# A change to a kernel

A Trainium2 kernel in raw Bass. Each change is traced through the code before it is run; then its result is given, and at the end why.

## The inputs

From the reference program:

~~~python
kernel_name = 'mk_dlrm_tower_d1_rec_r8_ea4f64'
~~~

The reference program's inputs, by name, type and shape:

~~~text
dense_ctx: float32 [1024, 16]
ids: int32 [1024, 32]
tbl_0: float32 [1000, 16]
tbl_1: float32 [12500, 16]
tbl_2: float32 [125000, 16]
tbl_3: float32 [12500, 16]
tbl_4: float32 [125000, 16]
tbl_5: float32 [1250, 16]
tbl_6: float32 [1000, 16]
tbl_7: float32 [1000, 16]
tbl_8: float32 [1250, 16]
tbl_9: float32 [125000, 16]
tbl_10: float32 [1000, 16]
tbl_11: float32 [12500, 16]
tbl_12: float32 [125000, 16]
tbl_13: float32 [125000, 16]
tbl_14: float32 [1000, 16]
tbl_15: float32 [1250, 16]
tbl_16: float32 [125000, 16]
tbl_17: float32 [12500, 16]
tbl_18: float32 [125000, 16]
tbl_19: float32 [12500, 16]
tbl_20: float32 [1000, 16]
tbl_21: float32 [12500, 16]
tbl_22: float32 [125000, 16]
tbl_23: float32 [125000, 16]
tbl_24: float32 [125000, 16]
tbl_25: float32 [1000, 16]
tbl_26: float32 [125000, 16]
tbl_27: float32 [1000, 16]
tbl_28: float32 [1250, 16]
tbl_29: float32 [1000, 16]
tbl_30: float32 [125000, 16]
tbl_31: float32 [12500, 16]
W_top1: float32 [208, 512]
b_top1: float32 [512]
W_top2: float32 [512, 256]
b_top2: float32 [256]
W_top3: float32 [256, 1]
L0_rec_W0: float32 [32, 32, 64]
L0_rec_W1: float32 [32, 64, 64]
L0_rec_W2: float32 [32, 64, 64]
~~~

## The kernel

This version passes the check below.

~~~python
from contextlib import ExitStack
import concourse.bass as bass
from concourse import mybir
F32 = mybir.dt.float32
I32 = mybir.dt.int32
U32 = mybir.dt.uint32
ALU = mybir.AluOpType
RELU = mybir.ActivationFunctionType.Relu
SQUARE = mybir.ActivationFunctionType.Square
AX_X = mybir.AxisListType.X
B, M, D = 1024, 32, 16
K = 64
Q = 4
CHUNK = 512
PAIR = 2 * CHUNK
NP = B * D // PAIR
BP = PAIR // D
BC = CHUNK // D
GPP = BP // Q
T = M // Q
ST = 4
XT = 2
QB = 2
RING = 4
POOL_RING = 2
M_BUFS = 3
POOL_FROM = 2
F1, F2 = 512, 256
NCTX = 16
SLOTS = [(1, 0)]
for _p in range(1, NP):
    SLOTS += [(1, _p), (2, _p - 1)]
SLOTS += [(2, NP - 1)]
NS = len(SLOTS)
SLOT_OF = {s: i for i, s in enumerate(SLOTS)}
def v0_units(i):
    return 3 if i >= POOL_FROM else 4
UNIT_BASE = [0]
for _i in range(NS):
    UNIT_BASE.append(UNIT_BASE[-1] + v0_units(_i) + 4)
POOL_SEQ = [("x", 2)]
for _i in range(POOL_FROM, NS):
    POOL_SEQ.append(("u", _i))
    if SLOTS[_i][0] == 1 and SLOTS[_i][1] + 1 < NP:
        POOL_SEQ.append(("x", SLOTS[_i][1] + 1))
POOL_AT = {s: i for i, s in enumerate(POOL_SEQ)}
def build(nc, ids, limits, tables, wa, wb, wd, sel, selt, w1, w2, wt1, bt1, wt2, bt2, wt3, dense, out):
    ctx = ExitStack()
    with ctx:
        def sb(name, shape, dt=F32):
            return ctx.enter_context(nc.sbuf_tensor(name, shape, dt))
        def pb(name, shape):
            return ctx.enter_context(nc.psum_tensor(name, shape, F32))
        def sem(name):
            return ctx.enter_context(nc.semaphore(name))
        x0_dram = nc.dram_tensor("x0_scratch", [NP, 2 * M, PAIR], F32).ap()
        ids_sb = sb("ids_sb", [128, NP * GPP], I32)
        lim_sb = sb("lim_sb", [128, 2])
        rows_sb = sb("rows_sb", [128, NP * GPP], U32)
        gath = [sb(f"gath{i}", [128, GPP, D]) for i in range(2)]
        x0c = [sb(f"x0c{i}", [2 * M, CHUNK]) for i in range(2)]
        x_rep = sb("x_rep", [128, PAIR])
        x_rot = sb("x_rot", [128, XT, PAIR])
        xsq = sb("xsq", [2 * M, CHUNK])
        sums_sq = sb("sums_sq", [128, QB, PAIR])
        m_rep = sb("m_rep", [128, M_BUFS * T, PAIR])
        wa_sb = sb("wa_sb", [128, ST, K])
        wb_sb = sb("wb_sb", [128, ST, K])
        w0_sb = sb("w0_sb", [128, ST, K])
        wd_sb = sb("wd_sb", [2 * M, K])
        wdiag_sb = sb("wdiag_sb", [2 * M, K])
        sel_sb = sb("sel_sb", [2 * M, QB, 128])
        selt_sb = sb("selt_sb", [128, QB, 2 * M])
        w_sb = [None, sb("w1_sb", [128, 2, T, K]), sb("w2_sb", [128, 2, T, K])]
        b1_sb = sb("b1_sb", [128, F1 // 128])
        b2_sb = sb("b2_sb", [128, F2 // 128])
        wt3_sb = sb("wt3_sb", [128, F2 // 128])
        state = [sb(f"state{l}", [128, CHUNK]) for l in range(3)]
        z_sb = [sb(f"z{l}_sb", [128, NP, BC]) for l in range(3)]
        xb = [sb(f"xb{i}", [128, PAIR]) for i in range(2)]
        prod = sb("prod", [128, RING, 2, PAIR])
        prod_pool = sb("prod_pool", [128, POOL_RING, 2, PAIR])
        spare = (NP - 3) % M_BUFS * T
        z01 = m_rep[:, spare, :]
        z2c = m_rep[0:K + NCTX, spare + 1, :]
        wt2_sb = m_rep[:, spare + 2, :].rearrange("p (c f) -> p c f", f=F2)
        wt1a = m_rep[:, spare + 3, 0:F1]
        wt1b = m_rep[0:K + NCTX, spare + 3, F1:2 * F1]
        h1 = prod[:, 0:2, :, :].rearrange("p a b c -> p (a b) c")
        h2 = prod[:, 2, :, :]
        y_sb = prod[0:1, 3, 0, :]
        rep = [pb(f"rep{v}", [128, PAIR]) for v in range(2)]
        acc1 = pb("acc1", [128, CHUNK])
        acc2 = pb("acc2", [128, CHUNK])
        pair_sum = pb("pair_sum", [128, PAIR])
        acc0 = pair_sum[:, 0:CHUNK]
        acc_of = [acc0, acc1, acc2]
        top = [rep[0][:, 0:CHUNK], rep[0][:, CHUNK:PAIR], rep[1][:, 0:CHUNK], rep[1][:, CHUNK:PAIR]]
        ids_in = sem("ids_in")
        w0_in = sem("w0_in")
        w1_in = sem("w1_in")
        w2_in = sem("w2_in")
        top_in = sem("top_in")
        rows_ready = sem("rows_ready")
        w0_summed = sem("w0_summed")
        w0_ready = sem("w0_ready")
        diag_summed = sem("diag_summed")
        diag_ready = sem("diag_ready")
        gathered = [sem(f"gathered{i}") for i in range(2)]
        x0_stored = sem("x0_stored")
        x0c_in = [sem(f"x0c_in{i}") for i in range(2)]
        x_in = sem("x_in")
        m_in = [[sem(f"m_in{i}_{j}") for j in range(T // 2)] for i in range(M_BUFS)]
        sums_ready = sem("sums_ready")
        sq_ready = sem("sq_ready")
        sq_used = sem("sq_used")
        xsq_ready = sem("xsq_ready")
        first_x = sem("first_x")
        first_rep = sem("first_rep")
        l0_done = sem("l0_done")
        rep0_ready = sem("rep0_ready")
        rep1_ready = sem("rep1_ready")
        xb_ready = sem("xb_ready")
        unit_ready = sem("unit_ready")
        unit_used = sem("unit_used")
        pool_ready = sem("pool_ready")
        pool_used = sem("pool_used")
        state_ready = [sem(f"state_ready{l}") for l in range(3)]
        z_ready = [sem(f"z_ready{l}") for l in range(3)]
        z_in = [sem(f"z_in{i}") for i in range(2)]
        top_ready = sem("top_ready")
        top_read = sem("top_read")
        y_ready = sem("y_ready")
        out_done = sem("out_done")
        def after(eng, s, count):
            if count > 0:
                eng.wait_ge(s, count)
        def m_tiles(p, t, n):
            first = p % M_BUFS * T + t
            return m_rep[:, first:first + n, :]
        def m_loaded(eng, p, j):
            eng.wait_ge(m_in[p % M_BUFS][j], 16 * Q * (p // M_BUFS + 1))
        def x_multiplied(eng, p):
            if p < 2:
                eng.wait_ge(first_x, p + 1)
            else:
                eng.wait_ge(pool_ready, POOL_AT[("x", p)] + 1)
        def slot_read(eng, i):
            eng.wait_ge(unit_ready, UNIT_BASE[i + 1])
            if i >= POOL_FROM:
                eng.wait_ge(pool_ready, POOL_AT[("u", i)] + 1)
        block = ctx.enter_context(nc.Block())
        @block.sync
        def _(sp):
            sp.dma_start(ids_sb[:, :], ids).then_inc(ids_in, 16)
            sp.dma_start(lim_sb[:, :], limits).then_inc(ids_in, 16)
            for p in range(NP):
                sp.wait_ge(gathered[p % 2], 16 * GPP * (p // 2 + 1))
                dst = x0_dram[p].rearrange("(again m) c -> again (m c)", again=2).rearrange("again (r c) -> r again c", c=PAIR // Q)
                src = gath[p % 2][:, :, :].rearrange("r g d -> r (g d)")
                sp.dma_start(dst, src[:, None, :].to_broadcast([128, 2, PAIR // Q])).then_inc(x0_stored, 16)
                sp.wait_ge(x0_stored, 16 * (p + 1))
                after(sp, l0_done, p - 1)
                for a in range(2):
                    sp.dma_start(x0c[p % 2][M * a:M * a + M, :],
                                 x0_dram[p, 0:M, CHUNK * a:CHUNK * a + CHUNK]).then_inc(x0c_in[p % 2], 16)
                if p > 0:
                    x_multiplied(sp, p - 1)
                rows = x0_dram[p, 0:1, :]
                src = bass.AP(rows.tensor, rows.offset, [[PAIR, M], [0, Q], [1, PAIR]])
                sp.dma_start(x_rep[:, :], src).then_inc(x_in, 16)
                for t in range(XT):
                    rows = x0_dram[p, 1 + Q * t:2 + Q * t, :]
                    src = bass.AP(rows.tensor, rows.offset, [[PAIR, M], [PAIR, Q], [1, PAIR]])
                    sp.dma_start(x_rot[:, t, :], src).then_inc(x_in, 16)
                if p >= M_BUFS:
                    slot_read(sp, SLOT_OF[(2, p - M_BUFS)])
                for j in range(T // 2):
                    for q in range(Q):
                        m = T * q + 2 * j
                        rows = x0_dram[p, m:m + 1, :]
                        src = bass.AP(rows.tensor, rows.offset, [[0, M], [1, 2 * PAIR]])
                        dst = m_tiles(p, 2 * j, 2)[M * q:M * q + M]
                        sp.dma_start(dst, src).then_inc(m_in[p % M_BUFS][j], 16)
            slot_read(sp, SLOT_OF[(2, NP - 3)])
            for src, dst in ((wt1[0:2 * K, :], wt1a), (wt1[2 * K:3 * K + NCTX, :], wt1b), (wt2, wt2_sb), (wt3, wt3_sb[:, :]),
                             (bt1, b1_sb[:, :]), (bt2, b2_sb[:, :]), (dense, z2c[K:K + NCTX, :])):
                sp.dma_start(dst, src).then_inc(top_in, 16)
            for half in range(2):
                ps = slice(NP // 2 * half, NP // 2 * half + NP // 2)
                for l, dst in ((0, z01[0:K, :]), (1, z01[K:2 * K, :]), (2, z2c[0:K, :])):
                    sp.wait_ge(z_ready[l], ps.stop)
                    v = dst.rearrange("k (p a b) -> k p a b", a=2, b=BC)
                    for a in range(2):
                        sp.dma_start(v[:, ps, a, :], z_sb[l][K * a:K * a + K, ps, :]).then_inc(z_in[half], 16)
            sp.wait_ge(y_ready, Q)
            sp.dma_start(out.rearrange("b one -> one b"), y_sb).then_inc(out_done, 16)
            sp.wait_ge(out_done, 16)
        @block.gpsimd
        def _(pool):
            def gather(p, first, count):
                after(pool, x0_stored, 16 * (p - 1))
                for g in range(first, first + count):
                    pool.indirect_dma_start(
                        out=gath[p % 2][:, g, :], out_offset=None, in_=tables,
                        in_offset=bass.IndirectOffsetOnAxis(ap=rows_sb[:, p * GPP + g:p * GPP + g + 1], axis=0),
                    ).then_inc(gathered[p % 2], 16)
            def product(at, in0, in1):
                if at < POOL_RING:
                    pool.wait_ge(l0_done, at + 1)
                else:
                    pool.wait_ge(pool_used, at - POOL_RING + 1)
                nc.gpsimd.tensor_tensor(prod_pool[:, at % POOL_RING], in0, in1[:, None, :].to_broadcast([128, 2, PAIR]),
                                        ALU.mult).then_inc(pool_ready, 1)
            def layer0_product(p):
                pool.wait_ge(x_in, 16 * (1 + XT) * (p + 1))
                product(POOL_AT[("x", p)], x_rot[:, :, :], x_rep)
            def unit(i):
                l, p = SLOTS[i]
                m_loaded(pool, p, T // 2 - 1)
                pool.wait_ge(xb_ready, i - POOL_FROM + 1)
                product(POOL_AT[("u", i)], m_tiles(p, T - 2, 2), xb[i % 2])
            pool.wait_ge(rows_ready, 1)
            for p in range(3):
                gather(p, 0, GPP)
            gather(3, 0, GPP // 2)
            layer0_product(2)
            gather(3, GPP // 2, GPP // 2)
            for i in range(POOL_FROM, NS):
                l, p = SLOTS[i]
                if l == 1:
                    unit(i)
                    if p + 2 < NP:
                        gather(p + 2, 0, 4)
                    if p + 1 < NP:
                        layer0_product(p + 1)
                    if p + 2 < NP:
                        gather(p + 2, 4, 2)
                else:
                    more = 3 < p + 3 < NP
                    if more:
                        gather(p + 3, 6, 5)
                    unit(i)
                    if more:
                        gather(p + 3, 11, 5)
        @block.vector
        def _(dve):
            dve.wait_ge(ids_in, 32)
            nc.vector.tensor_scalar(rows_sb[:, :], ids_sb[:, :], lim_sb[:, 0:1], lim_sb[:, 1:2],
                                    ALU.min, ALU.add).then_inc(rows_ready, 1)
            dve.wait_ge(w0_in, 5 * 16)
            nc.vector.tensor_tensor(w0_sb[:, 0:XT, :], wa_sb[:, 0:XT, :], wb_sb[:, 0:XT, :], ALU.add)
            nc.vector.tensor_tensor(wa_sb[:, XT:ST, :], wa_sb[:, XT:ST, :], wb_sb[:, XT:ST, :], ALU.add).then_inc(w0_summed, 1)
            dve.wait_ge(w0_summed, 1)
            nc.vector.tensor_scalar(w0_sb[:, XT:ST, :], wa_sb[:, XT:ST, :], 0.5, None, ALU.mult).then_inc(w0_ready, 1)
            dve.wait_ge(diag_summed, 1)
            nc.vector.tensor_tensor(wdiag_sb[:, :], wd_sb[:, :], acc1[0:2 * M, 0:K], ALU.subtract).then_inc(diag_ready, 1)
            def first_layer0(p):
                dve.wait_ge(x_in, 16 * (1 + XT) * (p + 1))
                nc.vector.tensor_tensor(prod_pool[:, p], x_rot[:, :, :], x_rep[:, None, :].to_broadcast([128, XT, PAIR]),
                                        ALU.mult).then_inc(first_x, 1)
            def unit(number, in0, in1):
                after(dve, unit_used, number - RING + 1)
                nc.vector.tensor_tensor(prod[:, number % RING], in0, in1[:, None, :].to_broadcast([128, 2, PAIR]),
                                        ALU.mult).then_inc(unit_ready, 1)
            def sum_d(l, p):
                dve.wait_ge(state_ready[l], p + 1)
                nc.vector.tensor_reduce(out=z_sb[l][:, p, :], in_=state[l][:, :].rearrange("k (b d) -> k b d", d=D),
                                        op=ALU.add, axis=AX_X).then_inc(z_ready[l], 1)
            first_layer0(0)
            dve.wait_ge(state_ready[0], 1)
            for v in range(2):
                for q in range(Q):
                    last = nc.vector.tensor_copy(rep[v][M * q:M * q + M, CHUNK:PAIR], state[0][K + M * v:K + M * v + M, :])
                last.then_inc(first_rep, 1)
            for i, (l, p) in enumerate(SLOTS):
                base, nv = UNIT_BASE[i], v0_units(i)
                if i >= POOL_FROM:
                    dve.wait_ge(xb_ready, i - POOL_FROM + 1)
                else:
                    dve.wait_ge(rep0_ready, i + 1)
                if i == 0:
                    dve.wait_ge(first_rep, 1)
                for u in range(nv):
                    m_loaded(dve, p, u)
                    unit(base + u, m_tiles(p, 2 * u, 2), rep[0])
                    if u == 1 and l == 1:
                        sum_d(0, p)
                dve.wait_ge(rep1_ready, i + 1)
                if i == 0:
                    dve.wait_ge(first_rep, 2)
                for u in range(T // 2):
                    m_loaded(dve, p, u)
                    unit(base + nv + u, m_tiles(p, 2 * u, 2), rep[1])
                    if i == 0 and u == 0:
                        first_layer0(1)
                    if u == 0 and l == 1 and p > 0:
                        sum_d(1, p - 1)
                    if u == 0 and i == NS - 1:
                        sum_d(1, NP - 1)
                    if u == 1 and l == 1 and p > 1:
                        sum_d(2, p - 2)
                    if u == 1 and i == NS - 1:
                        sum_d(2, NP - 2)
            sum_d(2, NP - 1)
            dve.wait_ge(top_ready, 2 * (F1 + F2) // 128 + 1)
            for j in range(2, Q):
                nc.vector.tensor_copy(y_sb[:, B // Q * j:B // Q * j + B // Q],
                                      top[0][M * j:M * j + 1, 0:B // Q]).then_inc(y_ready, 1)
        @block.scalar
        def _(act):
            for src, dst, signal in ((wa, wa_sb[:, :, :], w0_in), (wb, wb_sb[:, :, :], w0_in), (wd, wd_sb[:, :], w0_in),
                                     (selt, selt_sb[:, :, :], w0_in), (sel, sel_sb[:, :, :], w0_in),
                                     (w1, w_sb[1][:, :, :, :], w1_in), (w2, w_sb[2][:, :, :, :], w2_in)):
                act.dma_start(dst, src).then_inc(signal, 16)
            def relu_state(l, p):
                after(act, z_ready[l], p)
                if l < 2 and p > 0:
                    act.wait_ge(rep1_ready, SLOT_OF[(l + 1, p - 1)] + 1)
                nc.scalar.activation(state[l][:, :], acc_of[l][:, :], RELU).then_inc(state_ready[l], 1)
            def relu_slot(i):
                act.wait_ge(unit_used, UNIT_BASE[i + 1])
                if i >= POOL_FROM:
                    act.wait_ge(pool_used, POOL_AT[("u", i)] + 1)
                relu_state(*SLOTS[i])
            def relu0(p):
                act.wait_ge(l0_done, p + 1)
                relu_state(0, p)
            def squares(p):
                act.wait_ge(x0c_in[p % 2], 32 * (p // 2 + 1))
                after(act, l0_done, p)
                nc.scalar.activation(xsq[:, :], x0c[p % 2][:, :], SQUARE).then_inc(xsq_ready, 1)
                for t in range(QB):
                    act.wait_ge(sums_ready, QB * p + t + 1)
                    after(act, sq_used, p)
                    nc.scalar.activation(sums_sq[:, t, :], pair_sum[:, :], SQUARE).then_inc(sq_ready, 1)
            def replicate(i, v, chunks=2):
                l, p = SLOTS[i]
                act.wait_ge(state_ready[l - 1], p + 1)
                for a in range(chunks):
                    for q in range(Q):
                        last = nc.scalar.copy(rep[v][M * q:M * q + M, CHUNK * a:CHUNK * a + CHUNK],
                                              state[l - 1][K * a + M * v:K * a + M * v + M, :])
                last.then_inc(rep1_ready if v else rep0_ready, 1)
            squares(0)
            relu0(0)
            replicate(0, 0, 1)
            replicate(0, 1, 1)
            for i, (l, p) in enumerate(SLOTS):
                if i > 0:
                    act.wait_ge(unit_ready, UNIT_BASE[i])
                    replicate(i, 1)
                    relu_slot(i - 1)
                if l == 1 and p + 1 < NP:
                    squares(p + 1)
                if i == 0:
                    relu0(1)
                if l == 2 and p + 2 < NP:
                    relu0(p + 2)
                if i + 1 < NS:
                    act.wait_ge(unit_ready, UNIT_BASE[i] + v0_units(i))
                    replicate(i + 1, 0)
                    if i + 1 >= POOL_FROM:
                        act.wait_ge(rep0_ready, i + 2)
                        if i - 1 >= POOL_FROM:
                            act.wait_ge(pool_ready, POOL_AT[("u", i - 1)] + 1)
                        nc.scalar.copy(xb[(i + 1) % 2][:, :], rep[0][:, :]).then_inc(xb_ready, 1)
            relu_slot(NS - 1)
            act.wait_ge(top_in, 7 * 16)
            g = 0
            for half in range(2):
                for mt in range(F1 // 128):
                    act.wait_ge(top_ready, g + 1)
                    nc.scalar.activation(h1[:, mt, CHUNK * half:CHUNK * half + CHUNK], top[g % 4], RELU,
                                         bias=b1_sb[:, mt:mt + 1]).then_inc(top_read, 1)
                    g += 1
            for half in range(2):
                for mt in range(F2 // 128):
                    act.wait_ge(top_ready, g + 1)
                    nc.scalar.activation(h2[:, mt, CHUNK * half:CHUNK * half + CHUNK], top[g % 4], RELU,
                                         bias=b2_sb[:, mt:mt + 1]).then_inc(top_read, 1)
                    g += 1
            act.wait_ge(top_ready, g + 1)
            for j in range(2):
                nc.scalar.copy(y_sb[:, B // Q * j:B // Q * j + B // Q],
                               top[0][M * j:M * j + 1, 0:B // Q]).then_inc(y_ready, 1)
        @block.tensor
        def _(pe):
            def pair_sums(p, t):
                n = QB * p + t
                pe.wait_ge(x0c_in[p % 2], 32 * (p // 2 + 1))
                if t == 0:
                    after(pe, state_ready[0], p)
                else:
                    pe.wait_ge(sq_ready, n)
                for a in range(2):
                    last = nc.tensor.matmul(pair_sum[:, CHUNK * a:CHUNK * a + CHUNK], sel_sb[M * a:M * a + M, t, :],
                                            x0c[p % 2][M * a:M * a + M, :], start=True, stop=True)
                last.then_inc(sums_ready, 1)
            def layer0(p):
                pe.wait_ge(sq_ready, QB * p + QB)
                for t in range(QB):
                    for a in range(2):
                        last = nc.tensor.matmul(acc0[K * a:K * a + K, :], w0_sb[:, XT + t, :],
                                                sums_sq[:, t, CHUNK * a:CHUNK * a + CHUNK], start=t == 0, stop=False)
                last.then_inc(sq_used, 1)
                x_multiplied(pe, p)
                at = p if p < 2 else POOL_AT[("x", p)] % POOL_RING
                for t in range(XT):
                    for a in range(2):
                        last = nc.tensor.matmul(acc0[K * a:K * a + K, :], w0_sb[:, t, :],
                                                prod_pool[:, at, t, CHUNK * a:CHUNK * a + CHUNK], start=False, stop=False)
                if p >= 2:
                    last.then_inc(pool_used, 1)
                pe.wait_ge(xsq_ready, p + 1)
                for a in range(2):
                    last = nc.tensor.matmul(acc0[K * a:K * a + K, :], wdiag_sb[M * a:M * a + M, :],
                                            xsq[M * a:M * a + M, :], start=False, stop=True)
                last.then_inc(l0_done, 1)
            def unit(acc, src, ws, start, stop, used):
                for k, w in enumerate(ws):
                    for a in range(2):
                        last = nc.tensor.matmul(acc[K * a:K * a + K, :], w, src[:, k, CHUNK * a:CHUNK * a + CHUNK],
                                                start=start and k == 0, stop=stop and k == 1)
                last.then_inc(used, 1)
            pe.wait_ge(w0_ready, 1)
            for t in range(QB):
                last = nc.tensor.matmul(acc1[0:2 * M, 0:K], selt_sb[:, t, :], w0_sb[:, XT + t, :], start=t == 0, stop=t == QB - 1)
            last.then_inc(diag_summed, 1)
            pair_sums(0, 0)
            pair_sums(0, 1)
            pe.wait_ge(diag_ready, 1)
            layer0(0)
            pe.wait_ge(w1_in, 16)
            pe.wait_ge(w2_in, 16)
            for i, (l, p) in enumerate(SLOTS):
                base, nv = UNIT_BASE[i], v0_units(i)
                acc, w = acc_of[l], w_sb[l]
                pooled = i >= POOL_FROM
                after(pe, state_ready[l], p)
                for n in range(nv + 4):
                    pe.wait_ge(unit_ready, base + n + 1)
                    v, u = (0, n) if n < nv else (1, n - nv)
                    unit(acc, prod[:, (base + n) % RING], [w[:, v, 2 * u + k, :] for k in range(2)],
                         n == 0, not pooled and n == nv + 3, unit_used)
                    if l == 1 and p + 1 < NP:
                        if n == 3:
                            pair_sums(p + 1, 0)
                        if n == 5:
                            pair_sums(p + 1, 1)
                    if i == 0 and n == 6:
                        layer0(1)
                    if l == 2 and p + 2 < NP and n == 0:
                        layer0(p + 2)
                if pooled:
                    at = POOL_AT[("u", i)]
                    pe.wait_ge(pool_ready, at + 1)
                    unit(acc, prod_pool[:, at % POOL_RING], [w[:, 0, T - 2 + k, :] for k in range(2)], False, True, pool_used)
            pe.wait_ge(top_in, 7 * 16)
            g = 0
            for half in range(2):
                pe.wait_ge(z_in[half], 6 * 16)
                cols = slice(CHUNK * half, CHUNK * half + CHUNK)
                for mt in range(F1 // 128):
                    f = slice(128 * mt, 128 * mt + 128)
                    after(pe, top_read, g - 3)
                    nc.tensor.matmul(top[g % 4], wt1a[:, f], z01[:, cols], start=True, stop=False)
                    nc.tensor.matmul(top[g % 4], wt1b[:, f], z2c[:, cols], start=False, stop=True).then_inc(top_ready, 1)
                    g += 1
            for half in range(2):
                cols = slice(CHUNK * half, CHUNK * half + CHUNK)
                for mt in range(F2 // 128):
                    pe.wait_ge(top_read, max(g - 3, (half + 1) * (F1 // 128)))
                    for kt in range(F1 // 128):
                        last = nc.tensor.matmul(top[g % 4], wt2_sb[:, kt, 128 * mt:128 * mt + 128], h1[:, kt, cols],
                                                start=kt == 0, stop=kt == F1 // 128 - 1)
                    last.then_inc(top_ready, 1)
                    g += 1
            pe.wait_ge(top_read, g)
            for kt in range(F2 // 128):
                for j in range(Q):
                    last = nc.tensor.matmul(top[0][M * j:M * j + 1, 0:B // Q], wt3_sb[:, kt:kt + 1],
                                            h2[:, kt, B // Q * j:B // Q * j + B // Q],
                                            start=kt == 0, stop=kt == F2 // 128 - 1)
            last.then_inc(top_ready, 1)
def kernel(**inputs):
    import numpy as np
    import concourse.bacc as bacc
    from concourse.bass_utils import run_bass_kernel_spmd
    nc = bacc.Bacc("TRN2", target_bir_lowering=False, num_devices=1)
    tbls = [np.asarray(inputs[f"tbl_{f}"]) for f in range(M)]
    sizes = np.array([t.shape[0] for t in tbls])
    firsts = np.concatenate([[0], np.cumsum(sizes)[:-1]])
    w0 = np.asarray(inputs["L0_rec_W0"])
    k = np.arange(1, M // 2 + 1).reshape(ST, 1, Q) + np.zeros((1, M, 1), int)
    m = np.arange(M).reshape(1, M, 1) + np.zeros((ST, 1, Q), int)
    pm, ph = m.ravel(), (m + k).ravel() % M
    twice = (k.ravel() < M // 2).astype(np.float32)[:, None]
    def by_pair(a):
        return a.reshape(ST, 128, K).transpose(1, 0, 2)
    sel = np.zeros((M, ST * 128), np.float32)
    sel[pm, np.arange(ST * 128)] = 1
    sel[ph, np.arange(ST * 128)] = 1
    sel = sel.reshape(M, ST, 128)[:, XT:]
    def by_tile(w):
        return np.asarray(w).reshape(Q, T, 2, M, K).transpose(0, 3, 2, 1, 4).reshape(128, 2, T, K)
    def by_column(v, n):
        return np.asarray(v).reshape(n, 128).T
    ids = np.asarray(inputs["ids"]).reshape(NP, Q, GPP, M).transpose(3, 1, 0, 2).reshape(128, -1)
    args = {
        "ids": ids,
        "limits": np.repeat(np.stack([sizes - 1, firsts], 1).astype(np.float32), Q, axis=0),
        "tables": np.concatenate(tbls, axis=0),
        "wa": by_pair(w0[pm, ph]),
        "wb": by_pair(np.where(twice, w0[ph, pm], np.zeros_like(w0[ph, pm]))),
        "wd": np.tile(w0[np.arange(M), np.arange(M)], (2, 1)),
        "sel": np.tile(sel, (2, 1, 1)),
        "selt": np.tile(sel.transpose(2, 1, 0), (1, 1, 2)),
        "w1": by_tile(inputs["L0_rec_W1"]),
        "w2": by_tile(inputs["L0_rec_W2"]),
        "wt1": np.asarray(inputs["W_top1"]),
        "bt1": by_column(inputs["b_top1"], F1 // 128),
        "wt2": np.asarray(inputs["W_top2"]).reshape(F1 // 128, 128, F2).transpose(1, 0, 2),
        "bt2": by_column(inputs["b_top2"], F2 // 128),
        "wt3": by_column(inputs["W_top3"], F2 // 128),
        "dense": np.asarray(inputs["dense_ctx"]).T,
    }
    arrays, aps = {}, []
    for name, a in args.items():
        a = np.ascontiguousarray(a)
        arrays[f"in_{name}"] = a
        aps.append(nc.dram_tensor(f"in_{name}", a.shape, mybir.dt.from_np(a.dtype), kind="ExternalInput").ap())
    aps.append(nc.dram_tensor("out_y", (B, 1), F32, kind="ExternalOutput").ap())
    build(nc, *aps)
    r = run_bass_kernel_spmd(nc, [arrays], core_ids=[0])
    return r.results[0]["out_y"]
~~~

## The check

Each version is built for the chip and then run in the instruction-level simulator with its race detector on. The run must end, and the outputs must be finite and agree with the reference within bounds. A version can fail by a data race, a semaphore race, a deadlock, NaN or inf, wrong values, a read of memory that it has not written, or a refusal by the build. The simulator fills memory that was never written with NaN and refuses most reads of bytes that still belong to an earlier tile. The race detector takes semaphore waits and drains, with what follows from them, as order. Queue order serves between TensorE's matmuls and transposes, except in the row-tile case below; on another engine it does not order a compute instruction's write after an earlier compute instruction's read, whatever the distance. It also counts as data races, when nothing orders them, two engines on one PSUM bank and 32-partition quadrant, reads included; two matmuls from different row tiles of one tiling mode into one bank and quadrant; and two Pool instructions in which different Q7 cores both read or both write the same 16 partitions, the cores being counted from each operand's start partition. A wait on an engine's compute instruction covers its earlier compute instructions. Most reads of SBUF or PSUM bytes last written under another tensor's name are refused, padding included.

## Change 1, to the kernel above

~~~diff
--- before.py
+++ after.py
@@ -24,7 +24,7 @@
 RING = 4
 POOL_RING = 2
 M_BUFS = 3
-POOL_FROM = 2
+POOL_FROM = 3
 F1, F2 = 512, 256
 NCTX = 16
 SLOTS = [(1, 0)]
@@ -38,6 +38,7 @@
 UNIT_BASE = [0]
 for _i in range(NS):
     UNIT_BASE.append(UNIT_BASE[-1] + v0_units(_i) + 4)
+SUMS_AT = [(3, 5), (4, 6)] + [(0, 3)] * NS
 POOL_SEQ = [("x", 2)]
 for _i in range(POOL_FROM, NS):
     POOL_SEQ.append(("u", _i))
@@ -198,12 +199,14 @@
             sp.wait_ge(out_done, 16)
         @block.gpsimd
         def _(pool):
-            def gather(p, first, count):
-                after(pool, x0_stored, 16 * (p - 1))
-                for g in range(first, first + count):
+            def gather(first, count):
+                for n in range(first, min(first + count, NP * GPP)):
+                    p, g = n // GPP, n % GPP
+                    if g == 0:
+                        after(pool, x0_stored, 16 * (p - 1))
                     pool.indirect_dma_start(
                         out=gath[p % 2][:, g, :], out_offset=None, in_=tables,
-                        in_offset=bass.IndirectOffsetOnAxis(ap=rows_sb[:, p * GPP + g:p * GPP + g + 1], axis=0),
+                        in_offset=bass.IndirectOffsetOnAxis(ap=rows_sb[:, n:n + 1], axis=0),
                     ).then_inc(gathered[p % 2], 16)
             def product(at, in0, in1):
                 if at < POOL_RING:
@@ -221,28 +224,24 @@
                 pool.wait_ge(xb_ready, i - POOL_FROM + 1)
                 product(POOL_AT[("u", i)], m_tiles(p, T - 2, 2), xb[i % 2])
             pool.wait_ge(rows_ready, 1)
-            for p in range(3):
-                gather(p, 0, GPP)
-            gather(3, 0, GPP // 2)
+            gather(0, 56)
             layer0_product(2)
-            gather(3, GPP // 2, GPP // 2)
+            gather(56, 16)
+            ahead = 72
             for i in range(POOL_FROM, NS):
                 l, p = SLOTS[i]
                 if l == 1:
                     unit(i)
-                    if p + 2 < NP:
-                        gather(p + 2, 0, 4)
+                    gather(ahead, 4)
                     if p + 1 < NP:
                         layer0_product(p + 1)
-                    if p + 2 < NP:
-                        gather(p + 2, 4, 2)
+                    gather(ahead + 4, 2)
+                    ahead += 6
                 else:
-                    more = 3 < p + 3 < NP
-                    if more:
-                        gather(p + 3, 6, 5)
+                    gather(ahead, 5)
                     unit(i)
-                    if more:
-                        gather(p + 3, 11, 5)
+                    gather(ahead + 5, 5)
+                    ahead += 10
         @block.vector
         def _(dve):
             dve.wait_ge(ids_in, 32)
@@ -284,8 +283,10 @@
                 for u in range(nv):
                     m_loaded(dve, p, u)
                     unit(base + u, m_tiles(p, 2 * u, 2), rep[0])
-                    if u == 1 and l == 1:
+                    if u == 1 and l == 1 and p < 2:
                         sum_d(0, p)
+                    if u == 1 and l == 1 and p > 0:
+                        sum_d(1, p - 1)
                 dve.wait_ge(rep1_ready, i + 1)
                 if i == 0:
                     dve.wait_ge(first_rep, 2)
@@ -294,14 +295,12 @@
                     unit(base + nv + u, m_tiles(p, 2 * u, 2), rep[1])
                     if i == 0 and u == 0:
                         first_layer0(1)
-                    if u == 0 and l == 1 and p > 0:
-                        sum_d(1, p - 1)
-                    if u == 0 and i == NS - 1:
+                    if u == 0 and l == 2 and p + 2 < NP:
+                        sum_d(0, p + 2)
+                    if u == 1 and l == 2 and p > 0:
+                        sum_d(2, p - 1)
+                    if u == 1 and i == NS - 1:
                         sum_d(1, NP - 1)
-                    if u == 1 and l == 1 and p > 1:
-                        sum_d(2, p - 2)
-                    if u == 1 and i == NS - 1:
-                        sum_d(2, NP - 2)
             sum_d(2, NP - 1)
             dve.wait_ge(top_ready, 2 * (F1 + F2) // 128 + 1)
             for j in range(2, Q):
@@ -326,14 +325,14 @@
             def relu0(p):
                 act.wait_ge(l0_done, p + 1)
                 relu_state(0, p)
-            def squares(p):
+            def square_x(p):
                 act.wait_ge(x0c_in[p % 2], 32 * (p // 2 + 1))
                 after(act, l0_done, p)
                 nc.scalar.activation(xsq[:, :], x0c[p % 2][:, :], SQUARE).then_inc(xsq_ready, 1)
-                for t in range(QB):
-                    act.wait_ge(sums_ready, QB * p + t + 1)
-                    after(act, sq_used, p)
-                    nc.scalar.activation(sums_sq[:, t, :], pair_sum[:, :], SQUARE).then_inc(sq_ready, 1)
+            def square(p, t):
+                act.wait_ge(sums_ready, QB * p + t + 1)
+                after(act, sq_used, p)
+                nc.scalar.activation(sums_sq[:, t, :], pair_sum[:, :], SQUARE).then_inc(sq_ready, 1)
             def replicate(i, v, chunks=2):
                 l, p = SLOTS[i]
                 act.wait_ge(state_ready[l - 1], p + 1)
@@ -342,29 +341,46 @@
                         last = nc.scalar.copy(rep[v][M * q:M * q + M, CHUNK * a:CHUNK * a + CHUNK],
                                               state[l - 1][K * a + M * v:K * a + M * v + M, :])
                 last.then_inc(rep1_ready if v else rep0_ready, 1)
-            squares(0)
+            def copy_xb(i):
+                if i < POOL_FROM:
+                    return
+                act.wait_ge(rep0_ready, i + 1)
+                if i - 2 >= POOL_FROM:
+                    act.wait_ge(pool_ready, POOL_AT[("u", i - 2)] + 1)
+                nc.scalar.copy(xb[i % 2][:, :], rep[0][:, :]).then_inc(xb_ready, 1)
+            square_x(0)
+            square(0, 0)
+            square(0, 1)
             relu0(0)
             replicate(0, 0, 1)
             replicate(0, 1, 1)
             for i, (l, p) in enumerate(SLOTS):
+                nxt = p + 1 if l == 1 and p + 1 < NP else None
                 if i > 0:
                     act.wait_ge(unit_ready, UNIT_BASE[i])
                     replicate(i, 1)
-                    relu_slot(i - 1)
-                if l == 1 and p + 1 < NP:
-                    squares(p + 1)
                 if i == 0:
+                    square_x(1)
+                    square(1, 0)
+                    square(1, 1)
                     relu0(1)
+                elif i > 1 and nxt is not None:
+                    square_x(nxt)
+                    square(nxt, 0)
                 if l == 2 and p + 2 < NP:
                     relu0(p + 2)
                 if i + 1 < NS:
                     act.wait_ge(unit_ready, UNIT_BASE[i] + v0_units(i))
                     replicate(i + 1, 0)
-                    if i + 1 >= POOL_FROM:
-                        act.wait_ge(rep0_ready, i + 2)
-                        if i - 1 >= POOL_FROM:
-                            act.wait_ge(pool_ready, POOL_AT[("u", i - 1)] + 1)
-                        nc.scalar.copy(xb[(i + 1) % 2][:, :], rep[0][:, :]).then_inc(xb_ready, 1)
+                    copy_xb(i + 1)
+                if i == 1:
+                    square_x(nxt)
+                    square(nxt, 0)
+                    square(nxt, 1)
+                elif i > 1 and nxt is not None:
+                    square(nxt, 1)
+                if i > 0:
+                    relu_slot(i - 1)
             relu_slot(NS - 1)
             act.wait_ge(top_in, 7 * 16)
             g = 0
@@ -443,19 +459,16 @@
                     v, u = (0, n) if n < nv else (1, n - nv)
                     unit(acc, prod[:, (base + n) % RING], [w[:, v, 2 * u + k, :] for k in range(2)],
                          n == 0, not pooled and n == nv + 3, unit_used)
-                    if l == 1 and p + 1 < NP:
-                        if n == 3:
-                            pair_sums(p + 1, 0)
-                        if n == 5:
-                            pair_sums(p + 1, 1)
+                    if l == 1 and p + 1 < NP and n in SUMS_AT[i]:
+                        pair_sums(p + 1, SUMS_AT[i].index(n))
                     if i == 0 and n == 6:
                         layer0(1)
-                    if l == 2 and p + 2 < NP and n == 0:
-                        layer0(p + 2)
                 if pooled:
                     at = POOL_AT[("u", i)]
                     pe.wait_ge(pool_ready, at + 1)
                     unit(acc, prod_pool[:, at % POOL_RING], [w[:, 0, T - 2 + k, :] for k in range(2)], False, True, pool_used)
+                if i > 0 and l == 1 and p + 1 < NP:
+                    layer0(p + 1)
             pe.wait_ge(top_in, 7 * 16)
             g = 0
             for half in range(2):
~~~

### Trace

1. Hunks in order.
 - `POOL_FROM` 2→3: alters `v0_units`, `UNIT_BASE`, `POOL_SEQ` and `POOL_AT`, so slot 2 no longer uses the Pool product.
 - New `SUMS_AT` gives the PE step for each `pair_sums` (slot 0: 3, 5; slot 1: 4, 6; others: 0, 3).
 - Pool `gather(first, count)` now takes a flat index n over `NP*GPP` = 256 and waits on `x0_stored` only at g == 0. The call schedule uses `ahead`.
 - DVE: `sum_d(0,·)`, `sum_d(1,·)` and `sum_d(2,·)` move among slots and units (`z_sb`, `state`, `z_ready`).
 - ACT: `squares` is split into `square_x` and `square`. `copy_xb` is factored out. `relu_slot(i - 1)` moves from the top of the iteration to its end.
 - PE: `pair_sums` follows `SUMS_AT`. `layer0(p + 1)` runs at the end of slot (1,p) for i > 0, instead of `layer0(p + 2)` inside slot (2,p).

2. Constants. NP = 16 and NS = 32. SLOTS[0]=(1,0), [1]=(1,1), [2]=(2,0), [3]=(1,2), [4]=(2,1), ..., [29]=(1,15), [30]=(2,14), [31]=(2,15). UNIT_BASE = 0, 8, 16, 24, 31, 38, ... since slots 0 to 2 have 4+4 units and the rest 3+4. POOL_SEQ = x2, u3, x3, u4, u5, x4, u6, ..., so POOL_AT is x2=0, u3=1, x3=2, u4=3, u5=4, x4=5.

3. Does PE consume Pool products in POOL_SEQ order? `layer0(2)` ends slot 1 (x2), slot 3 takes u3 and is followed by `layer0(3)` (x3), slot 4 takes u4, and slot 5 takes u5 followed by `layer0(4)` (x4). The orders are equal. For at = 0 and 1 the Pool waits `l0_done` 1 and 2, which cover the `first_layer0` products in the same two ring slots. At = 2 waits `pool_used` 1. The ring holds.

4. Gathers. `gather(0, 56)` covers p = 0, 1, 2 and half of p = 3. At g == 0 of p = 2 it waits `x0_stored` 16, and at p = 3 it waits 32, so each `gath` buffer has been read out. Later pieces of one p sit behind that wait on the same Pool stream, and no later store of that parity can occur before the gathers of p complete. `gather(56, 16)` reaches n = 71 and `ahead` starts at 72. The `min` keeps n below 256. Total issued: slots 3 to 31 supply 14 l==1 slots × 6 plus 15 l==2 slots × 10 = 234, and 72 + 234 = 306 ≥ 256, so every index is gathered.

5. Slot 0, ACT and PE. ACT runs `square_x(0)`, `square(0,0)`, `square(0,1)`, `relu0(0)` and two `replicate(0, ·, 1)`, the same stream as before. PE issues `pair_sums(1,0)` at n = 3 and `(1,1)` at n = 5. `square(1,t)` waits `sums_ready` 3 and 4. `layer0(1)` at n = 6 waits `sq_ready` 4. `relu0(1)` waits `l0_done` 2, `z_ready[0]` 1 (DVE `sum_d(0, 0)` at u == 1 of slot 0) and `rep1_ready` 1. All are reachable. ACT then waits `unit_ready` 4, does `replicate(1, 0)` with state_ready[0] ≥ 2, and `copy_xb(1)` returns at once.

6. Slot 1, ACT by hand. At i = 1 it waits `unit_ready` 8, then runs `replicate(1, 1)`. Formerly `relu_slot(0)` followed here; that call is gone from this place. Neither `if i == 0` nor `elif i > 1` applies, and l = 1 skips `relu0`. Next is `act.wait_ge(unit_ready, UNIT_BASE[1] + v0_units(1))` = 12, then `replicate(2, 0)`. Only after `square_x(2)`, `square(2,0)` and `square(2,1)` comes `relu_slot(0)`.

7. Question: what does `replicate(2, 0)` need? SLOTS[2] = (2,0), so `act.wait_ge(state_ready[l - 1], p + 1)` is state_ready[1] ≥ 1. The only writer of state_ready[1] is `relu_state(1, p)`, called through `relu_slot` for a slot with l == 1. The first such call is `relu_slot(0)`, which stands later in the same ACT stream, in the same iteration. ACT would wait for its own later instruction, so this wait can never be met.

8. Does ACT even get there? DVE slot 1 issues `unit(8)` and `unit(9)`, raising `unit_ready` to 10. After u == 1, `if u == 1 and l == 1 and p < 2` runs `sum_d(0, 1)`, where state_ready[0] ≥ 2 is met by `relu0(1)`. Then the new `if u == 1 and l == 1 and p > 0` runs `sum_d(1, 0)`, whose `dve.wait_ge(state_ready[1], 1)` again needs `relu_slot(0)`. DVE stops with `unit_ready` at 10 plus nothing more. ACT needs 12 in step 6. So the first closed cycle is ACT on `unit_ready` 12 against DVE on state_ready[1] 1; the wait of step 7 is a second, independent one behind it.

9. Could another party break the cycle? `unit_ready` is incremented only by DVE's `unit`, since `first_layer0` raises `first_x` and Pool raises `pool_ready`. PE has used units 0 to 9 and waits for `unit_ready` 11; it increments neither semaphore. Nothing else calls `relu_state` with l = 1.

10. Later trips. For (2,p) with 1 ≤ p ≤ 14, slot 2p+2 is replicated in iteration 2p+1, while slot (1,p) = 2p−1 is relu'd at the end of iteration 2p, so that distance suffices. At the tail, `replicate(31, 0)` in iteration 30 needs state_ready[1] ≥ 16 from `relu_slot(29)`, which ends the same iteration: the same self-wait. The two ends of SLOTS, where the layers sit closer, are what the moved call misses.

11. Is there a race before the stall? `replicate(1, 1)` still waits `unit_ready` 8, so the rep[1] readers of slot 0 are finished. `relu0(1)` overwrites state[0] after z_ready[0] 1, and rep1_ready 1 is a completed wait on ACT's own copies. `pair_sums(1,0)` waits state_ready[0] 1 before it writes acc0's bank, and `layer0(1)` waits for both squares. No bank of `rep` is touched by two engines without a wait: ACT's write of rep[0] follows `unit_ready` 4. No new operand shape appears, so a build refusal over operands is not indicated.

12. Weighing. The stall in slot 1 is certain on every schedule, being made of semaphore waits in program order, and nothing earlier looks faulty. The forecast is a deadlock with DVE waiting on state_ready[1] ≥ 1 and ACT on unit_ready ≥ 12.

Verdict before the run: it deadlocks (chance of passing: 2 in 100).

### Result

The version deadlocked.

~~~text
DeadlockException: Deadlock detected!
simulate(): machine quiescent with 6 timeline(s) still parked — deadlock:
  Core 0: DVE waits for ACT, ACT waits for DVE.
  Core 0: DVE is stuck at I-1525 (TensorReduce, kernel.py:267): state_ready1 (Sem143) is 0 and must be >= 1. ACT I-2411 (Activation, kernel.py:319) would add 1, but comes 15 instructions after I-2392, where ACT is stuck; 15 more instructions would add to it.
  Core 0: ACT is stuck at I-2392 (EventSemaphore, just before kernel.py:341): unit_ready (Sem138) is 10 and must be >= 12. DVE I-1528 (TensorTensor, kernel.py:263) would add 1, but comes 2 instructions after I-1525, where DVE is stuck; 216 more instructions would add to it.
  Core 0: SP is stuck at I-140 (DMACopy, kernel.py:185): unit_ready (Sem138) is 10 and must be >= 24. DVE I-1528 (TensorTensor, kernel.py:263) would add 1, but comes 2 instructions after I-1525, where DVE is stuck; 216 more instructions would add to it.
  Core 0: PL is stuck at I-749 (EventSemaphore, just before kernel.py:216): xb_ready (Sem137) is 0 and must be >= 1. ACT I-2437 (TensorCopy, kernel.py:350) would add 1, but comes 36 instructions after I-2392, where ACT is stuck; 28 more instructions would add to it.
  Core 0: PE is stuck at I-3514 (EventSemaphore, just before kernel.py:439): state_ready1 (Sem143) is 0 and must be >= 1. ACT I-2411 (Activation, kernel.py:319) would add 1, but comes 15 instructions after I-2392, where ACT is stuck; 15 more instructions would add to it.
~~~

## Trying a fix

Steps 7, 8 and 10 found it: `state_ready1` stays 0 because `relu_slot(0)` stands behind ACT's wait for `unit_ready` 12, while DVE stops at 10. Both short ends, iterations 1 and NS - 2, need `relu_slot(i - 1)` before `replicate(i + 1, 0)`; the others keep the late place.

~~~diff
--- before.py
+++ after.py
@@ -360,4 +360,6 @@
                     act.wait_ge(unit_ready, UNIT_BASE[i])
                     replicate(i, 1)
+                    if i in (1, NS - 2):
+                        relu_slot(i - 1)
                 if i == 0:
                     square_x(1)
@@ -380,5 +382,5 @@
                 elif i > 1 and nxt is not None:
                     square(nxt, 1)
-                if i > 0:
+                if i > 0 and i not in (1, NS - 2):
                     relu_slot(i - 1)
             relu_slot(NS - 1)
~~~

`relu_slot(0)` needs only `unit_used` 8, so DVE passes `sum_d(1, 0)` and ACT reaches `unit_ready` 12. `relu_slot(29)` needs `rep1_ready` 31, which `replicate(30, 1)` gives just before, and `z_ready[1]` 15 from slot 29. Each slot is still relu'd once, in order. The remaining risk is a fault that the early stop hid in the moved sums, the flat gathers or the later `layer0`; their waits, traced through the middle and both ends, close no cycle. Chance of passing: 90 in 100.

The patched version passed the check.

The run confirms that with the early calls in iterations 1 and 30 the waits are met, and that the gathers, sums and later `layer0` run clean in the simulator; the patched version was not run on a chip. It cures the fault. It gives up the late `relu_slot(i - 1)` in those two iterations. Both ends were patched together, so neither is proven alone.

## Why change 1 failed

Each engine's stream runs in order, so an increment never comes if it stands behind the wait that it must meet, or behind another wait that cannot end before that one does. Before the change, every iteration with i > 0 called `relu_slot(i - 1)` directly after `replicate(i, 1)`, ahead of the next slot's copies. The Trainium skill's "Debugging Trainium Hangs" lists unsatisfiable semaphore waits as a usual cause, so a chip would hang too (not run).

The trace in hindsight. The forecast was right, and steps 6 to 8 decided it. Step 9 is false in "PE has used units 0 to 9 and waits for `unit_ready` 11". Slot 1 starts with `after(pe, state_ready[l], p)`, that is `state_ready[1]` ≥ 1, so PE has used only units 0 to 7 and is parked there, as the message says. The conclusion of that step stands, since PE increments neither semaphore. The self-wait of step 7 and the tail self-wait of step 10 were not reached. The patched version has neither, because the early call is made at i = 1 and i = 30.

To carry over. When a call that produces a semaphore count is moved later in an engine's stream, check every wait it now stands behind, on that engine and through the others. Do so for the first and last trips, where a pipelined slot order brings producer and consumer closer together than in the middle.
